# A change to a kernel

A Trainium2 kernel in raw Bass. Each change is traced through the code before it is run; then its result is given, and at the end why.

## The inputs

The reference program's inputs, by name, type and shape:

~~~text
L0_attn_x: float32 [2, 1024, 128]
L0_attn_time_mix_k: float32 [1, 1, 128]
L0_attn_time_mix_v: float32 [1, 1, 128]
L0_attn_time_mix_r: float32 [1, 1, 128]
L0_attn_time_decay: float32 [128]
L0_attn_time_first: float32 [128]
L0_attn_Wk: float32 [128, 128]
L0_attn_Wv: float32 [128, 128]
L0_attn_Wr: float32 [128, 128]
L0_attn_Wo: float32 [128, 128]
L0_ffn_Ws: float32 [128, 8]
L0_ffn_bs: float32 [8]
L0_ffn_Wg: float32 [8, 128, 344]
L0_ffn_Wu: float32 [8, 128, 344]
L0_ffn_Wd: float32 [8, 344, 128]
L1_attn_Wq: float32 [128, 128]
L1_attn_Wk: float32 [128, 128]
L1_attn_Wv: float32 [128, 128]
L1_attn_Wg: float32 [128, 128]
L1_attn_Wo: float32 [128, 128]
L1_attn_gn_w: float32 [128]
L1_attn_gn_b: float32 [128]
L1_ffn_rw1: float32 [128, 128]
L1_ffn_rb1: float32 [128]
L1_ffn_rw2: float32 [128, 8]
L1_ffn_rb2: float32 [8]
L1_ffn_we1: float32 [8, 128, 512]
L1_ffn_be1: float32 [8, 512]
L1_ffn_we2: float32 [8, 512, 128]
L1_ffn_be2: float32 [8, 128]
~~~

## The kernel

This version passes the check below. Parts that the changes do not touch are left out, as marked.

~~~python
from contextlib import ExitStack
import numpy as np
import concourse.bass as bass
from concourse import mybir
F32 = mybir.dt.float32
F32R = mybir.dt.float32r
BF16 = mybir.dt.bfloat16
I32 = mybir.dt.int32
ALU = mybir.AluOpType
ACT = mybir.ActivationFunctionType
AX = mybir.AxisListType
P = 128
NB, S = 2, 1024
T = NB * S
NT = S // P
HALF = 512
NH = S // HALF
HT = HALF // P
E, K = 8, 2
# ... lines 20 to 22 left out
WE = [W0, W1]
# ... lines 24 to 27 left out
GRP = 4
NSB = GRP * -(-(K * S // P + E - 1) // GRP)
NS = NB * NSB
NG = NS // GRP
BODY = 2 * GRP
# ... lines 33 to 40 stand in the diff
NCH = S // P
EPS = 1e-5
BETWEEN = [(4, 1, {"sum": 2, "square": 3, "var": 4, "tr": NCH - 2}),
           (5, 0, {"square": 0, "var": 0, "tr": 1, "z": 2, "logits": 3, "pick": 4, "count": 4, "slots": 5, "tanh": 5})]
RSQRT_MAGIC = float(0x5F3759DF)
MIX, DECAY, FIRST, RB1 = 0, 3, 4, 5
WS = 6
BS = WS + 2 * E
NCOL = BS + 2 * E
K_ID, K_BLOCK, K_GQ, K_GK = (P * i for i in range(4))
K_TIE = 4 * P
K_SEG = K_TIE + E * E
# ... lines 53 to 56 left out
K_QUAD = K_G128 + 1
K_PART = K_QUAD + 4
NCONST = K_PART + 3
B_TRI, B_ONE, B_SEL = 0, P, 2 * P
NBC = B_SEL + E * P
M_MIX, M_O, M_QK, M_VG, M_RO, M_R1 = 0, 3 * P, 4 * P, 8 * P, 10 * P, 11 * P
NSQ = 12 * P
NBIAS = F1 + P
class Steps:
    def __init__(self, sem, names):
        self.sem, self.names = sem, list(names)
    def done(self, rnd, name):
        return rnd * len(self.names) + (self.names.index(name) + 1)
# ... lines 70 to 77 left out
def build_block(nc, x_in, w0_in, w1_in, cols_in, sq_in, gn_in, const_in, bconst_in, bias_in, rope_in, decay_in, out):
    ctx = ExitStack()
    with ctx:
        def sb(name, shape, dt=F32):
            return ctx.enter_context(nc.sbuf_tensor(name, shape, dt))
        def sem(name):
            return ctx.enter_context(nc.semaphore(name))
        xs_dram = [nc.dram_tensor(f"slots_in{b}", [NSB * P, P], F32).ap() for b in range(NB)]
# ... lines 86 to 88 left out
        colv = sb("colv", [P, NCOL])
        sq = sb("sq", [P, NSQ])
        const = sb("const", [P, NCONST])
        bconst = sb("bconst", [P, NBC], BF16)
        bparts = sb("bparts", [P, NBIAS], BF16)
# ... lines 94 to 101 left out
        beats = sb("beats", [P, 2, NT * E * E])
# ... lines 103 to 125 left out
        ys = sb("ys", [P, 2, GRP, P])
        yg = sb("yg", [P, K, NT, P])
        AR = 9344
        arena = sb("arena", [P, AR])
# ... lines 130 to 133 left out
            cursor[0] += n
            assert cursor[0] <= AR
            return heads(ap, *shape) if len(shape) > 1 else ap
# ... lines 137 to 143 stand in the diff
        rw_pp, rw_aa, rw_bb = (carve(1 + S) for _ in range(3))
        rw_ex = carve(NH, 4, HALF)
        rw_th = zT[:]
        rw_t = carve(HALF)
        rw_w = carve(6, P)
        rw_v = carve(5)
# ... lines 150 to 155 left out
        r_qm = heads(beats[:, 0, :], 4, P)
# ... lines 157 to 160 left out
        r_osq = beats[:, 1, :]
        r_st = carve(3, HT * H)
        r_mean = carve(HT * H)
        bank = [ctx.enter_context(nc.psum_tensor(f"bank{i}", [P, HALF], F32)) for i in range(8)]
        up = bank[0:4]
        hT = bank[4:6]
        xT = bank[6]
        ybank = bank[7]
        ntr = bank[5:7]
# ... lines 170 to 184 stand in the diff
        added = sem("added")
        mixed = sem("mixed")
        split_hi = sem("split_hi")
# ... lines 188 to 194 stand in the diff
        NM_ACT = Steps(sem("nm_act"), [f"{s}{i}" for s in ("sq", "xnT") for i in range(NH)])
        ROUTE = ["lg", "gt", "eq", "tie", "beat", "rank", "sel", "pick0", "pick1", "picked", "two", "gap",
                 "cnt", "pre", "sum", "tile127", "tiles_i", "tiles", "end", "start", "before", "base", "slot", "mine",
                 "pos", "idx", "ended", "owner", "te", "w0", "w1"]
        RT_PE = [Steps(sem("rt0_pe"), ["logits", "count"]), Steps(sem("rt1_pe"), ["z0", "z1", "logits", "count"])]
        RT_ACT = [Steps(sem("rt0_act"), ["tanh"]), Steps(sem("rt1_act"), ["z0", "z1", "tanh"])]
        RT_DVE = [Steps(sem("rt0_dve"), ROUTE), Steps(sem("rt1_dve"), ["res0", "res1"] + ROUTE)]
        ADDS = ["a0"] + [s for t in range(1, NT) for s in (f"a{t}", f"b{t - 1}")] + [f"b{NT - 1}"]
        ADD_DVE = Steps(sem("add_dve"), ADDS)
        ADD_POOL = Steps(sem("add_pool"), [f"{n}{s}_{i}" for i in range(NH) for n in "mx" for s in range(K)])
# ... lines 205 to 220 left out
        RW_SET = Steps(sem("rw_set"), [f"omm{i}" for i in range(3)] + [f"w{i}" for i in range(6)]
                       + ["neg", "pp0", "aa0", "bb0"])
        RW_EXP = Steps(sem("rw_exp"), ["exp"])
        RW_EXPS = Steps(sem("rw_exps"), [f"exp{i}" for i in range(NH)])
# ... lines 225 to 236 stand in the diff
                         + [f"cross{c}", f"kv{c}"]
                         + ([f"tr{c + 1}"] if c + 1 < NCH else []) + ([f"proj{c + 2}"] if c + 2 < NCH else [])]
                      + [f"out{NCH - 1}_{q}" for q in range(4)])
        RO_PE = Steps(sem("ro_pe"), [s for i in range(NH) for s in (f"oT{i}", f"o{i}")])
        KT = [f"kT{{0}}_{q}" for q in range(4)] + ["qgT{0}"]
        RE_ACT = Steps(sem("re_act"), ["v0", "gate0"] + [s.format(0) for s in KT] + ["v1", "gate1"]
# ... lines 243 to 247 left out
        RO_ACT = Steps(sem("ro_act"), ["oc1", "sq1"] + [f"oT{i}" for i in range(NH)])
        GN = [["sum", "cen"], ["var", "eps", "guess"] + NEWTON, ["norm", "gw"], ["gb", "og"]]
        ROPE = ["t1_", "t2_", "qk", "qg", "kg"]
        RE_DVE = Steps(sem("re_dve"), [f"{s}0" for s in ROPE] + ["qm0"]
# ... lines 252 to 256 left out
        RO_DVE = Steps(sem("ro_dve"), [n + "_1" for part in GN for n in part] + [f"x{i}" for i in range(NH)])
# ... lines 258 to 261 left out
        def w_part(k, e, lo):
            own = w[:, 2 * e * WE[k]:2 * (e + 1) * WE[k]]
            down = own[:, 2 * WD[k]:].rearrange("p (c s d) -> p c s d", c=CH[k], s=2)[:, :, lo, :]
            return own[:, lo * WD[k]:(lo + 1) * WD[k]], down
        def w_raw(k, e):
            own = stage[k][:, e, :]
            return own[:, 0:WD[k]], heads(own[:, WD[k]:], CH[k], P)
        def group(slots, q):
            b, g = divmod(q, NG // NB)
            return slots[b].rearrange("(j p) d -> p j d", p=P)[:, g * GRP:(g + 1) * GRP, :]
# ... lines 272 to 278 left out
        def squares(f):
            return beats[:, :, :].rearrange("p a b -> p (a b)") if f in (1, 2) else zT[:]
        def norm_views(f, b, i):
            rows = slice(b * NT + i * HT, b * NT + (i + 1) * HT)
            return (xn[:, norm_slot(f, b), i * HT:(i + 1) * HT, :], x[:, rows, :],
# ... lines 284 to 286 left out
        def expert_loop(eng, first, body, rest):
            first()
# ... lines 289 to 292 left out
            rest()
        @block.sync
        def _(sp):
# ... lines 296 to 313 stand in the diff
                for q in range(NG + 4):
                    if q >= 4:
                        i = q - 4
                        sp.wait_ge(ex.y_copied, GRP // 2 * (vq + i + 1) + 1)
                        sp.dma_start(group(ys_dram, i), ys[:, i % 2, :, :]).then_inc(ex.st_ys[i % 2], 16)
                    if q < NG:
                        sp.wait_ge(scattered, NB * n + q // (NG // NB) + 1)
                        if q >= 2:
                            sp.wait_ge(ex.xT_ready, vq + q - 1)
                        sp.dma_start(xs[:, q % 2, :, :], group(xs_dram, q)).then_inc(ld_xs[q % 2], 16)
            experts(0)
            sp.wait_ge(mixed, NB)
            for e in range(E):
                sp.dma_start(stage[1][:, e, :], w1_in[e, :, :]).then_inc(ld_w[e], 16)
# ... lines 328 to 330 left out
            for b in range(NB):
                sp.wait_ge(added, NB * SUB[5] + b + 1)
                sp.dma_start(out[:, b * NT:(b + 1) * NT, :], x[:, b * NT:(b + 1) * NT, :]).then_inc(st_out, 16)
            sp.wait_ge(st_out, 16 * NB)
        @block.tensor
        def _(pe):
# ... lines 337 to 339 left out
            def after(steps, rnd, name):
                pe.wait_ge(steps.sem, steps.done(rnd, name))
            def norm(f, b):
                for i in range(NH):
                    norm_half(f, b, i, ntr[i])
            def norm_half(f, b, i, to):
                after(NORM, norm_round(f, b), f"xn{i}")
                for t in range(HT):
                    last = nc.tensor.transpose(to[:, t * P:(t + 1) * P], xn[:, norm_slot(f, b), i * HT + t, :], ident)
                last.then_inc(NM_PE.sem, 1)
            def route(f, b):
                route_logits(f, b)
                route_count(f, b, rbank)
            def route_logits(f, b):
                if KIND[f] == 1:
                    after(NM_ACT, norm_round(f, b), f"xnT{NH - 1}")
                    for i in range(NH):
                        route_hidden(f, b, i, zbank[i])
                route_scores(f, b, rbank)
# ... lines 359 to 361 left out
            def route_scores(f, b, to):
# ... lines 363 to 365 left out
                src = (xnT[:, 1:1 + S], zT)[k]
                for t in range(NT):
                    if k == 1 and t % HT == 0:
                        after(RT_ACT[1], CALL[f] * NB + b, f"z{t // HT}")
                    last = mm(to[:, t * E:(t + 1) * E], src[:, t * P:(t + 1) * P],
                              colv[:, WS + k * E:WS + (k + 1) * E], start=True, stop=True)
                last.then_inc(RT_PE[k].sem, 1)
            def route_count(f, b, to):
                k = KIND[f]
                after(RT_DVE[k], CALL[f] * NB + b, "sel")
                mm(to[:, 64:128], bconst[:, B_TRI:B_TRI + P], sel[:], start=True, stop=True)
                mm(to[:, 128:192], bconst[:, B_ONE:B_ONE + P], sel[:], start=True, stop=True).then_inc(RT_PE[k].sem, 1)
            def experts(f):
# ... lines 379 to 385 left out
                def transpose_in(q, i, passes):
                    pe.wait_ge(ld_xs[i], 16 * (SUB[f] * NR + passes))
                    for t in range(GRP):
                        last = nc.tensor.transpose(xT[:, t * P:(t + 1) * P], xs[:, i, t, :], ident)
                    last.then_inc(ex.xT_ready, 1)
                def project_up(j, i, e, q):
# ... lines 392 to 406 left out
                    for po, s in parts:
                        last = mm(po, lo, w_of(k, e, s, n), start=False, stop=True)
                    last.then_inc(ex.up_ready, 1)
                def transpose_h(j, i):
                    pe.wait_ge(ex.h_done, v0 + (j + 1 + 2))
                    pe.wait_ge(ex.lo_ready, v0 + (j + 1))
                    for c in range(ch):
                        last = nc.tensor.transpose(hT[i % 2][:, c * P:(c + 1) * P], h[:, i % 2, c * P:(c + 1) * P], ident)
                    last.then_inc(ex.hT_ready, 1)
                def project_down(j, i, e, pair):
# ... lines 417 to 421 left out
                    for c in range(ch):
# ... lines 423 to 425 left out
                        last = mm(y[:, 0:P], lo, w_of(k, e, s, P), start=False, stop=(c == ch - 1), skip_group_check=True)
                    if k == 1:
                        last = mm(y[:, 0:P], bconst[:, bass.ds(e * P + B_SEL, P)], bparts[:, F1:NBIAS], start=False, stop=True,
                                  skip_group_check=True)
                    last.then_inc(ex.down_done, 1)
                def first():
                    after(RT_DVE[k], CALL[f] * NB + NB - 1, "te")
                    if CALL[f] == 0:
                        pe.wait_ge(split_lo, 2 * (k + 1) * E)
# ... lines 435 to 451 left out
                            transpose_in(q + 1, 0, r + 2)
                def rest():
                    transpose_h(NS - 1, BODY - 1)
# ... lines 455 to 463 stand in the diff
                        elif b and s == "r":
                            after(RW_ACT, b - 1, f"th{i}")
                        elif b:
                            after(RW_DVE, b - 1, f"n2{i}")
                        po = bank[first + i][:]
                        mm(po, rw_w[:, 2 * j, :], xnT[:, 1 + i * HALF:1 + (i + 1) * HALF], start=True, stop=False)
                        mm(po, rw_w[:, 2 * j + 1, :], xnT[:, i * HALF:(i + 1) * HALF], start=False, stop=True)\
                            .then_inc(RW_PE.sem, 1)
            def rwkv_out(b):
                for i in range(NH):
                    after(RW_DVE, b, f"rwkv{i}")
                    for t in range(HT):
                        last = mm(bank[6 + i][:, t * P:(t + 1) * P], rw_ex[:, i, 0, t * P:(t + 1) * P], sq[:, M_O:M_O + P],
                                  start=True, stop=True)
                    last.then_inc(RW_OUT.sem, 1)
            o = bank[7]
            def project(b, c):
# ... lines 481 to 487 left out
                mm(bank[1][:, 0:2 * P], xt, sq[:, M_VG:M_VG + 2 * P], start=True, stop=True).then_inc(RE_PE.sem, 1)
            def transpose(b, c):
                after(RE_DVE, b, f"kg{c}")
                for j, src in enumerate((r_qk[:, c % 2, 0:P], r_qk[:, c % 2, P:2 * P], r_qkg[:, c % 2, 0:P])):
                    last = nc.tensor.transpose(bank[2][:, j * P:(j + 1) * P], src, ident)
                last.then_inc(RE_PE.sem, 1)
            def within(b, c, q):
                after(RE_DVE, b, f"A{c}_{q}")
                for hd in range(4 * q, 4 * q + 4):
                    at = (c % HT) * P + hd * DH
                    last = mm(o[:, at:at + DH], r_A[:, c % 2, hd * P:(hd + 1) * P],
                              r_v[:, c % 3, hd * DH:(hd + 1) * DH],
                              start=False, stop=(hd == H - 1), skip_group_check=True)
                last.then_inc(RE_PE.sem, 1)
# ... lines 502 to 549 left out
            def between_left(b, c):
# ... lines 551 to 556 left out
                if c == at.get("logits"):
                    after(RT_DVE[1], v, "lg")
                if c == at.get("count"):
                    after(RT_DVE[1], v, "pre")
            def retention_end(b):
                for i in range(NH):
                    after(RE_DVE if i == 0 else RO_DVE, b, f"og_{i}")
                    for t in range(HT):
                        last = nc.tensor.transpose(bank[3][:, t * P:(t + 1) * P], r_og[:, i, t * P:(t + 1) * P], ident)
                    last.then_inc(RO_PE.sem, 1)
                    after(RO_ACT, b, f"oT{i}")
                    for t in range(HT):
                        last = mm(bank[5 + i][:, t * P:(t + 1) * P], r_ogT[:, i, t * P:(t + 1) * P], sq[:, M_RO:M_RO + P],
                                  start=True, stop=True)
                    last.then_inc(RO_PE.sem, 1)
                after(RO_DVE, b, f"x{NH - 1}")
# ... lines 573 to 595 stand in the diff
            for b in range(NB):
                norm(3, b)
                route(3, b)
            experts(3)
            norm(4, 0)
# ... lines 601 to 606 left out
            norm(5, 1)
            route(5, 1)
            experts(5)
        @block.scalar
        def _(act):
            def after(steps, rnd, name):
                act.wait_ge(steps.sem, steps.done(rnd, name))
            def run(dst, src, func, steps, **kw):
                nc.scalar.activation(dst, src, func, **kw).then_inc(steps.sem, 1)
            def split_weights(k, es):
                for e in es:
                    act.wait_ge(ld_w[e], 16 * (k + 1))
                    for dst, src in zip(w_part(k, e, 0), w_raw(k, e)):
                        nc.scalar.activation(dst, src, ACT.Copy).then_inc(split_hi, 1)
            def norm(f, b):
                norm_squares(f, b)
                norm_copy(f, b)
# ... lines 624 to 634 left out
            def route(f, b):
                route_hidden(f, b)
                route_weights(f, b)
# ... lines 638 to 644 left out
            def route_weights(f, b):
                k = KIND[f]
                v = CALL[f] * NB + b
                after(RT_DVE[k], v, "gap")
                run(gap[:, 1, :], gap[:, 0, :], ACT.Tanh, RT_ACT[k], scale=0.5)
            def experts(f):
# ... lines 651 to 671 left out
                def first():
# ... lines 673 to 736 left out
            def between(b, c):
# ... lines 738 to 745 left out
                if c == at.get("tanh"):
                    route_weights(f_next, b_next)
            def retention_end(b):
                square(b, 1)
                for i in range(NH):
# ... lines 751 to 764 stand in the diff
            rwkv_gate(0)
            norm(1, 1)
            rwkv_gate(1)
# ... lines 768 to 771 left out
            route(2, 0)
            norm(2, 1)
            route(2, 1)
# ... lines 775 to 783 stand in the diff
            experts(3)
            norm_copy(4, 0)
            retention_start(0)
# ... lines 787 to 791 left out
            norm(5, 1)
            route(5, 1)
            experts(5)
        @block.gpsimd
        def _(pool):
# ... lines 797 to 809 stand in the diff
                            .then_inc(scatter, 16)
                pool.wait_ge(scatter, 16 * K * NT * (NB * SUB[f] + b + 1))
                pool.sem_inc(scattered, 1)
            def gather_row(f, b):
                n = NB * SUB[f] + b
                for i in range(2):
                    pool.wait_ge(EX[KIND[f]].st_ys[i], 16 * (CALL[f] * NG // 2 + (b + 1) * NG // NB // 2 + 1))
# ... lines 817 to 821 left out
            def add(f, b):
                n, v = NB * SUB[f] + b, POOL_ADDS.index((f, b))
                after(RT_DVE[KIND[f]], CALL[f] * NB + b, "w1")
                if KIND[f] == 1:
                    after(RT_DVE[1], CALL[f] * NB + b, "res1")
                for i in range(NH):
                    tiles_of = slice(i * HT, (i + 1) * HT)
                    _, row, _, _, _, _ = norm_views(f, b, i)
                    for t in range(i * HT, (i + 1) * HT):
                        pool.wait_ge(gathered[t], 16 * K * (n + 1))
                    for s in range(K):
                        y = yg[:, s, tiles_of, :]
                        nc.gpsimd.tensor_tensor(y, y, per_token(cw[:, b, s, tiles_of]), ALU.mult).then_inc(ADD_POOL.sem, 1)
                    for s in range(K):
                        after(ADD_POOL, v, f"x0_{i}" if s else f"m1_{i}")
                        nc.gpsimd.tensor_tensor(row, row, yg[:, s, tiles_of, :], ALU.add).then_inc(ADD_POOL.sem, 1)
                after(ADD_POOL, v, f"x1_{NH - 1}")
                pool.sem_inc(added, 1)
            def norm(f, b):
                n = norm_round(f, b)
                var, y, t = (stat[:, a, :] for a in range(1, 4))
                def step(ins):
                    ins.then_inc(NORM.sem, 1)
                last = "guess"
                for i in range(3):
                    after(NORM, n, last)
                    step(nc.gpsimd.tensor_tensor(t, y, y, ALU.mult))
                    after(NORM, n, f"newton{i}a")
                    step(nc.gpsimd.tensor_tensor(t, t, var, ALU.mult))
                    after(NORM, n, f"newton{i}b")
                    step(nc.gpsimd.tensor_scalar(t, t, -0.5, 1.5, ALU.mult, ALU.add))
                    after(NORM, n, f"newton{i}c")
                    step(nc.gpsimd.tensor_tensor(y, y, t, ALU.mult))
                    last = f"newton{i}d"
                after(NORM, n, last)
                for i in range(NH):
                    dst, _, _, _, root, _ = norm_views(f, b, i)
                    step(nc.gpsimd.tensor_tensor(dst, dst, per_token(root), ALU.mult))
            def rwkv_denominators(b):
                for i in range(NH):
                    den, e1, e2 = (rw_ex[:, i, a, :] for a in range(1, 4))
                    after(RW_DVE, b, f"bb{i}")
# ... lines 864 to 879 stand in the diff
            add(2, 0)
            gather_row(2, 1)
# ... lines 882 to 887 left out
            norm(4, 1)
            norm(5, 0)
# ... lines 890 to 895 left out
        def _(dve):
            V = nc.vector
            def after(steps, rnd, name):
                dve.wait_ge(steps.sem, steps.done(rnd, name))
            def split_weights(k, es):
                for e in es:
                    for i, (dst, src, hi) in enumerate(zip(w_part(k, e, 1), w_raw(k, e), w_part(k, e, 0))):
                        dve.wait_ge(split_hi, 2 * (k * E + e) + i + 1)
                        V.tensor_tensor(dst, src, hi.bitcast(F32), ALU.subtract).then_inc(split_lo, 1)
# ... lines 905 to 907 left out
            def newton(steps, r, var, y, t, tag=""):
                last = "guess"
                for i in range(3):
# ... lines 911 to 916 left out
                    last = f"newton{i}d"
                after(steps, r, last + tag)
            def norm(f, b):
                norm_centred(f, b)
                norm_vars(f, b)
                norm_scaled(f, b)
# ... lines 923 to 927 left out
            def norm_scaled(f, b):
                norm_root(f, b)
                for i in range(NH):
                    norm_scale(f, b, i)
# ... lines 932 to 934 left out
            def norm_centre(f, b, i):
# ... lines 936 to 941 left out
                dst, src, total, _, _, _ = norm_views(f, b, i)
                V.scalar_tensor_tensor(dst, per_token(total), -1.0 / P, src, ALU.mult, ALU.add).then_inc(NORM.sem, 1)
            def norm_root(f, b):
                newton(NORM, norm_round(f, b), stat[:, 1, :], stat[:, 2, :], stat[:, 3, :])
            def norm_scale(f, b, i):
                after(NORM, norm_round(f, b), f"newton2d")
                dst, _, _, _, y, _ = norm_views(f, b, i)
                V.tensor_tensor(dst, dst, per_token(y), ALU.mult).then_inc(NORM.sem, 1)
            def norm_sum(f, b, i):
# ... lines 951 to 955 left out
                _, src, total, _, _, _ = norm_views(f, b, i)
                V.tensor_reduce(total, src, AX.X, ALU.add).then_inc(NORM.sem, 1)
# ... lines 958 to 966 left out
            def route(f, b):
                route_pick(f, b, rbank)
                route_slots(f, b, rbank)
                route_part(f, b, rbank, "weights")
            def route_pick(f, b, src):
                if KIND[f] == 1:
                    route_part(f, b, src, "res0")
                    route_part(f, b, src, "res1")
                for part in ("gt", "eq", "tie", "beat", "rank", "sel"):
                    route_part(f, b, src, part)
                route_part(f, b, src, "two")
            def route_slots(f, b, src):
                for part in ("cnt", "tiles", "end", "slot", "idx", "te"):
                    route_part(f, b, src, part)
# ... lines 981 to 989 left out
            def route_part(f, b, src, part):
# ... lines 991 to 996 left out
                def step(ins):
                    ins.then_inc(R.sem, 1)
# ... lines 999 to 1084 left out
            def experts(f):
# ... lines 1086 to 1088 left out
                def split_x(q, i):
                    dve.wait_ge(ex.xhi_ready, vq + (q + 1))
                    V.tensor_tensor(xT_lo[:, i, :], xT[:], xT_hi[:, i, :].bitcast(F32), ALU.subtract).then_inc(ex.xlo_ready, 1)
# ... lines 1092 to 1096 left out
                def split_h(j, i):
                    dve.wait_ge(ex.hi_ready, v0 + (j + 1))
                    V.tensor_tensor(hT_lo[:, i % HR, 0:ch * P], hT[i % 2][:, 0:ch * P], hT_hi[:, i % HR, 0:ch * P].bitcast(F32),
                                    ALU.subtract).then_inc(ex.lo_ready, 1)
# ... lines 1101 to 1107 left out
                def first():
# ... lines 1109 to 1127 left out
                expert_loop(dve, first, body, rest)
            def add_experts(f, b):
                n, v = NB * SUB[f] + b, DVE_ADDS.index((f, b))
                def add(s, t):
                    row = x[:, b * NT + t, :]
                    V.scalar_tensor_tensor(row, yg[:, s, t, :], cw[:, b, s, t:t + 1], row, ALU.mult, ALU.add)\
                        .then_inc(ADD_DVE.sem, 1)
                for t in range(NT):
                    dve.wait_ge(gathered[t], 16 * K * (n + 1))
                    add(0, t)
                    if t:
                        after(ADD_DVE, v, f"a{t - 1}")
                        add(1, t - 1)
                after(ADD_DVE, v, f"a{NT - 1}")
# ... lines 1142 to 1162 stand in the diff
            def rwkv_step(ins):
                ins.then_inc(RW_DVE.sem, 1)
            def rwkv_exponents(b, i):
                step = rwkv_step
# ... lines 1167 to 1172 stand in the diff
                    after(RW_DVE, b, f"e2{i - 1}")
                step(V.tensor_tensor_scan(pp1, w.to_broadcast([P, HALF]), k, start, ALU.add, ALU.max))
                after(RW_DVE, b, f"pp{i}")
                step(V.scalar_tensor_tensor(e1b, pp0, w, pp1, ALU.add, ALU.subtract))
                step(V.tensor_tensor(e2b, k, pp1, ALU.subtract))
                step(V.scalar_tensor_tensor(rw_t, k, u, pp0, ALU.add, ALU.max))
                after(RW_DVE, b, f"p{i}")
                step(V.tensor_tensor(e1, pp0, rw_t, ALU.subtract))
                step(V.scalar_tensor_tensor(e2, k, u, rw_t, ALU.add, ALU.subtract))
            def rwkv_sums(b, i):
                step = rwkv_step
                e1b, e2b, e1, e2 = (rw_ex[:, i, a, :] for a in range(4))
                num = e1b
                v = bank[2 + i][:]
                aa0, aa1, aa_start = rwkv_halves(rw_aa, i)
                _, bb1, bb_start = rwkv_halves(rw_bb, i)
                after(RW_EXPS, b, f"exp{i}")
                after(RW_PE, b, f"v{i}")
                after(RW_DVE, b, f"num{i - 1}" if i else f"e2{NH - 1}")
                step(V.tensor_tensor(rw_t, e2b, v, ALU.mult))
                after(RW_DVE, b, f"kv{i}")
                step(V.tensor_tensor_scan(aa1, e1b, rw_t, aa_start, ALU.mult, ALU.add))
                step(V.tensor_tensor_scan(bb1, e1b, e2b, bb_start, ALU.mult, ALU.add))
                after(RW_DVE, b, f"bb{i}")
                step(V.tensor_tensor(num, e1, aa0, ALU.mult))
                step(V.tensor_tensor(rw_t, e2, v, ALU.mult))
                after(RW_DVE, b, f"n2{i}")
                step(V.tensor_tensor(num, num, rw_t, ALU.add))
# ... lines 1201 to 1213 stand in the diff
                after(RW_DVE, b, f"wkv{i}")
# ... lines 1215 to 1227 stand in the diff
            def rotate(b, c):
                step = re_step
                after(RE_PE, b, f"proj{c}")
                for i, dst in enumerate((r_t1, r_t2)):
                    table = rope[:, i, c, :].unsqueeze(1).to_broadcast([P, 2 * H, DH])
                    step(V.tensor_tensor(heads(dst, 2 * H, DH), heads(bank[0][:, i * 2 * P:(i + 1) * 2 * P], 2 * H, DH),
# ... lines 1234 to 1238 left out
                step(V.tensor_tensor(qkg[:, 0:P], qk[:, 0:P], const[:, K_GQ:K_GQ + P], ALU.mult))
                step(V.tensor_tensor(qkg[:, P:2 * P], qk[:, P:2 * P], const[:, K_GK:K_GK + P], ALU.mult))
            def mask(b, c):
                after(RE_ACT, b, f"qgT{c}")
                re_step(V.tensor_tensor(r_qm, bank[2][:, 0:P].unsqueeze(1).to_broadcast([P, 4, P]),
                                        const[:, K_QMASK:K_QMASK + 4].unsqueeze(2).to_broadcast([P, 4, P]), ALU.mult))
            def head_norm(b, i, part):
# ... lines 1246 to 1249 left out
                def step(ins):
                    ins.then_inc(D.sem, 1)
# ... lines 1252 to 1291 left out
            def retention(b):
                step = re_step
                for c in range(NCH):
# ... lines 1295 to 1306 left out
                    step(V.scalar_tensor_tensor(r_S, r_S, const[:, K_G128:K_G128 + 1], r_kv, ALU.mult, ALU.add))
# ... lines 1308 to 1315 left out
            def retention_end(b):
                for i in range(NH):
                    after(RO_PE, b, f"o{i}")
                    rows = slice(b * NT + i * HT, b * NT + (i + 1) * HT)
                    V.tensor_tensor(x[:, rows, :], x[:, rows, :], heads(bank[5 + i][:], HT, P), ALU.add)\
# ... lines 1321 to 1387 stand in the diff
            experts(3)
            norm_scaled(4, 0)
            dve.wait_ge(ld_ret, 16 * 3)
# ... lines 1391 to 1398 left out
            route_part(5, 0, ntr[1], "weights")
            retention_end(1)
            norm(5, 1)
            route(5, 1)
            experts(5)
            add_experts(5, 1)
def constants():
# ... lines 1406 to 1409 left out
    const = np.zeros((P, NCONST), f32)
# ... lines 1411 to 1415 left out
    const[:, K_SEG:K_SEG + E * NT] = np.tile(np.arange(NT) > 0, E)
# ... lines 1417 to 1422 left out
    bconst = np.zeros((P, NBC), f32)
# ... lines 1424 to 1442 left out
def kernel(**inputs):
# ... lines 1444 to 1465 left out
    const, bconst, decay, rope = constants()
# ... lines 1467 to 1475 left out
~~~

## The check

Each version is built for the chip and then run in the instruction-level simulator with its race detector on. The run must end, and the outputs must be finite and agree with the reference within bounds. A version can fail by a data race, a semaphore race, a deadlock, NaN or inf, wrong values, a read of memory that it has not written, or a refusal by the build. The simulator fills memory that was never written with NaN and refuses most reads of bytes that still belong to an earlier tile.

## Change 1, to the kernel above

~~~diff
--- before.py
+++ after.py
@@ -33,8 +33,8 @@
 NR = NS // BODY
 NEXT = {0: 1, 2: 3, 3: 4}
 AHEAD = {"sum": 3, "centre": 4, "square": 5, "var": 6}
-POOL_ADDS = [(0, 0), (0, 1), (2, 0), (3, 0), (3, 1), (5, 0)]
-DVE_ADDS = [(2, 1), (5, 1)]
+POOL_ADDS = [(0, 0), (2, 0), (3, 0), (3, 1), (5, 0)]
+DVE_ADDS = [(0, 1), (2, 1), (5, 1)]
 HR = 4
 LAG = 3
 H, DH = 16, 8
@@ -137,7 +137,7 @@
         stage = [carve(E, W0)]
         start = yg[:, :, :, :].rearrange("p a b c -> p (a b c)")
         bconst_raw, bias_raw = start[:, 0:NBC], start[:, NBC:NBC + NBIAS]
-        bias_part = beats[:, 0, 0:NBIAS // 2].bitcast(BF16)
+        bias_part = start[:, 0:NBIAS // 2].bitcast(BF16)
         cursor[0] = 0
         stage.append(carve(E, W1))
         cursor[0] = 0
@@ -170,15 +170,18 @@
         rbank = bank[4]
         zbank = bank[0:2]
         score = bank[3:7]
-        ld_x = sem("ld_x")
-        ld_small = sem("ld_small")
+        ld_x = [sem(f"ld_x{b}") for b in range(NB)]
+        ld_const = sem("ld_const")
+        ld_bconst = sem("ld_bconst")
+        ld_bias = sem("ld_bias")
+        ld_sq = sem("ld_sq")
         ld_ret = sem("ld_ret")
         ld_w = [sem(f"ld_w{e}") for e in range(E)]
         ld_xs = [sem(f"ld_xs{i}") for i in range(2)]
         st_out = sem("st_out")
         zero_made = sem("zero_made")
         zero_kept = sem("zero_kept")
-        st_zero = sem("st_zero")
+        st_zero = [sem(f"st_zero{b}") for b in range(NB)]
         scatter = sem("scatter")
         scattered = sem("scattered")
         gathered = [sem(f"gathered{t}") for t in range(NT)]
@@ -188,7 +191,7 @@
         split_lo = sem("split_lo")
         ret_zero = sem("ret_zero")
         NEWTON = [f"newton{i}{s}" for i in range(3) for s in "abcd"]
-        SET_DVE = Steps(sem("set_dve"), ["bconst", "p1", "r1", "b1", "p2", "r2", "b2", "p3", "b3"])
+        SETUP = Steps(sem("setup"), ["bconst", "p1", "r1", "b1", "p2", "r2", "m2", "b2", "p3", "m3", "b3"])
         NORM = Steps(sem("nm_dve"), [f"{s}{i}" for s in ("sum", "cen", "var") for i in range(NH)]
                    + ["eps", "guess"] + NEWTON + [f"xn{i}" for i in range(NH)])
         NM_PE = Steps(sem("nm_pe"), [f"tr{i}" for i in range(NH)])
@@ -225,12 +228,12 @@
         RW_PE = Steps(sem("rw_pe"), [f"{s}{i}" for s in "krv" for i in range(NH)])
         RW_OUT = Steps(sem("rw_out"), [f"o{i}" for i in range(NH)])
         RW_POOL = Steps(sem("rw_pool"), [f"{s}{i}" for i in range(NH) for s in ("d1", "den")])
-        RW_DEN = Steps(sem("rw_den"), RW_POOL.names)
         RW_ACT = Steps(sem("rw_act"), [f"th{i}" for i in range(NH)])
         RW_DVE = Steps(sem("rw_dve"), [f"{s}{i}" for i in range(NH) for s in ("pp", "e1b", "e2b", "p", "e1", "e2")]
                        + [f"{s}{i}" for i in range(NH) for s in
                           ("kv", "aa", "bb", "n1", "n2", "num")]
-                       + [f"{s}{i}" for i in range(NH) for s in ("rec", "wkv", "rwkv")] + [f"x{i}" for i in range(NH)])
+                       + [f"{s}{i}" for i in range(NH) for s in ("rec", "wkv", "rwkv")])
+        RW_ADD = Steps(sem("rw_add"), [f"x{i}" for i in range(NH)])
         RE_PE = Steps(sem("re_pe"), ["proj0", "tr0", "proj1"]
                       + [s for c in range(NCH) for s in
                          [s for q in range(4) for s in [f"sc{c}_{q}"] + ([f"out{c - 1}_{q}"] if c else [])]
@@ -296,18 +299,27 @@
             for k in range(2):
                 for i in range(2):
                     sp.sem_inc(EX[k].st_ys[i], 16)
-            sp.dma_start(x[:, :, :], x_in).then_inc(ld_x, 16)
-            for dst, src in ((const, const_in), (colv, cols_in), (bconst_raw, bconst_in), (bias_raw, bias_in),
-                             (sq, sq_in)):
-                sp.dma_start(dst[:, :], src).then_inc(ld_small, 16)
+            def load_x(b):
+                rows = slice(b * NT, (b + 1) * NT)
+                sp.dma_start(x[:, rows, :], x_in[:, rows, :]).then_inc(ld_x[b], 16)
+            def zero(b):
+                for q in range(b * NG // NB, (b + 1) * NG // NB):
+                    sp.dma_start(group(xs_dram, q), ys[:, q % 2, :, :]).then_inc(st_zero[b], 16)
+            load_x(0)
+            sp.dma_start(const[:, :], const_in).then_inc(ld_const, 16)
+            sp.dma_start(colv[:, :], cols_in).then_inc(ld_const, 16)
+            sp.dma_start(bconst_raw, bconst_in).then_inc(ld_bconst, 16)
+            load_x(1)
+            sp.dma_start(bias_raw, bias_in).then_inc(ld_bias, 16)
+            sp.wait_ge(zero_made, 1)
+            zero(0)
             for e in range(E):
                 sp.dma_start(stage[0][:, e, :], w0_in[e, :, :]).then_inc(ld_w[e], 16)
+            zero(1)
+            sp.dma_start(sq[:, :], sq_in).then_inc(ld_sq, 16)
             sp.dma_start(gn[:], gn_in).then_inc(ld_ret, 16)
             sp.dma_start(decay[:], decay_in).then_inc(ld_ret, 16)
             sp.dma_start(rope[:, :, :, :], rope_in).then_inc(ld_ret, 16)
-            sp.wait_ge(zero_made, 1)
-            for q in range(NG):
-                sp.dma_start(group(xs_dram, q), ys[:, q % 2, :, :]).then_inc(st_zero, 16)
             def experts(f):
                 k = KIND[f]
                 ex, vq, n = EX[k], CALL[f] * NG, SUB[f]
@@ -455,9 +467,9 @@
                     for i in range(LAG):
                         project_down(NS - LAG + i, BODY - LAG + i, owner_of(BODY - LAG + i), (NS - LAG + i) // 2)
                 expert_loop(pe, first, body, rest)
-            def rwkv_in(b):
+            def rwkv_in(b, which):
                 after(NM_ACT, norm_round(1, b), f"xnT{NH - 1}")
-                for s, j, first in (("k", 0, 0), ("r", 2, 4), ("v", 1, 2)):
+                for s, j, first in which:
                     for i in range(NH):
                         if b and s == "k":
                             after(RW_DVE, b - 1, f"e2{i}")
@@ -573,23 +585,29 @@
             for k in range(2):
                 pe.sem_inc(EX[k].hT_ready, 2)
                 pe.sem_inc(EX[k].down_done, HR)
-            pe.wait_ge(ld_small, 16 * 5)
-            for b in range(NB):
-                norm(0, b)
-                route(0, b)
+            pe.wait_ge(ld_const, 16 * 2)
+            norm(0, 0)
+            route_logits(0, 0)
+            norm(0, 1)
+            after(SETUP, 0, "bconst")
+            route_count(0, 0, rbank)
+            after(RT_DVE[0], 0, "pre")
+            route(0, 1)
             experts(0)
             norm(1, 0)
             after(RW_SET, 0, "bb0")
-            rwkv_in(0)
+            keys, others = [("k", 0, 0)], [("r", 2, 4), ("v", 1, 2)]
+            rwkv_in(0, keys + others)
             after(RW_ACT, 0, f"th{NH - 1}")
             norm(1, 1)
-            rwkv_in(1)
+            rwkv_in(1, keys)
             rwkv_out(0)
+            rwkv_in(1, others)
             after(RW_ACT, 1, f"th{NH - 1}")
             norm(2, 0)
             route(2, 0)
             rwkv_out(1)
-            after(RW_DVE, 1, f"x{NH - 1}")
+            after(RW_ADD, 1, f"x{NH - 1}")
             norm(2, 1)
             route(2, 1)
             experts(2)
@@ -751,14 +769,15 @@
                     after(RO_PE, b, f"oT{i}")
                     run(r_ogT[:, i, :], bank[3][:], ACT.Copy, RO_ACT)
             act.sem_inc(EX[1].h_done, 2)
-            act.wait_ge(ld_small, 16 * 5)
+            act.wait_ge(ld_const, 16 * 2)
             for b in range(NB):
                 norm(0, b)
-                route(0, b)
+            for b in range(NB):
                 split_weights(0, range(b * E // NB, (b + 1) * E // NB))
+                route_weights(0, b)
+            act.wait_ge(split_lo, 2 * E)
+            nc.scalar.activation(rw_v[:, 3:4], colv[:, DECAY:DECAY + 1], ACT.Exp).then_inc(RW_EXP.sem, 1)
             experts(0)
-            after(RW_SET, 0, "omm2")
-            nc.scalar.activation(rw_v[:, 3:4], colv[:, DECAY:DECAY + 1], ACT.Exp).then_inc(RW_EXP.sem, 1)
             norm_copy(1, 0)
             rwkv_exp(0, 0)
             rwkv_exp(0, 1)
@@ -775,9 +794,9 @@
             experts(2)
             act.wait_ge(EX[0].down_done, 2 * NS + HR)
             norm_copy(3, 0)
-            split_weights(1, range(E // 2))
+            split_weights(1, range(E // 4))
             route_hidden(3, 0)
-            split_weights(1, range(E // 2, E))
+            split_weights(1, range(E // 4, E))
             route_weights(3, 0)
             norm(3, 1)
             route(3, 1)
@@ -797,13 +816,55 @@
             nc.gpsimd.memset(ys[:, :, :, :], 0.0).then_inc(zero_made, 1)
             nc.gpsimd.memset(xnT[:, 0:1], 0.0).then_inc(zero_kept, 1)
             nc.gpsimd.memset(h[:, :, :], 0.0).then_inc(zero_kept, 1)
-            pool.wait_ge(st_zero, 16 * NG)
             def after(steps, rnd, name):
                 pool.wait_ge(steps.sem, steps.done(rnd, name))
+            def bias_setup():
+                def step(ins):
+                    ins.then_inc(SETUP.sem, 1)
+                pool.wait_ge(ld_bconst, 16)
+                step(nc.gpsimd.tensor_copy(bconst[:], bconst_raw))
+                pool.wait_ge(ld_const, 16 * 2)
+                pool.wait_ge(ld_bias, 16)
+                last = "bconst"
+                for i in range(3):
+                    after(SETUP, 0, last)
+                    step(nc.gpsimd.tensor_copy(bias_part, bias_raw))
+                    after(SETUP, 0, f"p{i + 1}")
+                    if i < 2:
+                        step(nc.gpsimd.tensor_tensor(bias_raw, bias_raw, bias_part, ALU.subtract))
+                        after(SETUP, 0, f"r{i + 1}")
+                    own = const[:, K_PART + i:K_PART + i + 1]
+                    if i == 0:
+                        step(nc.gpsimd.tensor_scalar(bparts[:], bias_part, own, None, ALU.mult))
+                    else:
+                        step(nc.gpsimd.tensor_scalar(bias_part, bias_part, own, None, ALU.mult))
+                        after(SETUP, 0, f"m{i + 1}")
+                        step(nc.gpsimd.tensor_tensor(bparts[:], bparts[:], bias_part, ALU.add))
+                    last = f"b{i + 1}"
+                after(SETUP, 0, last)
+            def rwkv_setup():
+                def step(ins):
+                    ins.then_inc(RW_SET.sem, 1)
+                pool.wait_ge(split_lo, 2 * E)
+                pool.wait_ge(ld_sq, 16)
+                for j in range(3):
+                    step(nc.gpsimd.tensor_scalar(rw_v[:, j:j + 1], colv[:, MIX + j:MIX + j + 1], -1.0, 1.0, ALU.mult, ALU.add))
+                after(RW_SET, 0, "omm2")
+                for j in range(3):
+                    w = sq[:, M_MIX + j * P:M_MIX + (j + 1) * P]
+                    step(nc.gpsimd.tensor_scalar(rw_w[:, 2 * j, :], w, colv[:, MIX + j:MIX + j + 1], None, ALU.mult))
+                    step(nc.gpsimd.tensor_scalar(rw_w[:, 2 * j + 1, :], w, rw_v[:, j:j + 1], None, ALU.mult))
+                after(RW_EXP, 0, "exp")
+                step(nc.gpsimd.tensor_scalar(rw_v[:, 4:5], rw_v[:, 3:4], -1.0, None, ALU.mult))
+                for buf, value in ((rw_pp, -1e30), (rw_aa, 0.0), (rw_bb, 0.0)):
+                    step(nc.gpsimd.memset(buf[:, 0:1], value))
+                after(RW_SET, 0, "bb0")
             def offset(b, s, t):
                 return bass.IndirectOffsetOnAxis(idx[:, b, s * NT + t:s * NT + t + 1], 0)
             def scatter_row(f, b):
                 after(RT_DVE[KIND[f]], CALL[f] * NB + b, "idx")
+                if f == 0:
+                    pool.wait_ge(st_zero[b], 16 * NG // NB)
                 for s in range(K):
                     for t in range(NT):
                         pool.indirect_dma_start(xs_dram[b], offset(b, s, t), xn[:, norm_slot(f, b), t, :], None)\
@@ -864,16 +925,16 @@
                     nc.gpsimd.tensor_tensor(den, e1, rw_bb[:, i * HALF:(i + 1) * HALF], ALU.mult).then_inc(RW_POOL.sem, 1)
                     after(RW_POOL, b, f"d1{i}")
                     nc.gpsimd.tensor_tensor(den, den, e2, ALU.add).then_inc(RW_POOL.sem, 1)
+            bias_setup()
             scatter_row(0, 0)
             scatter_row(0, 1)
+            rwkv_setup()
             gather_row(0, 0)
             add(0, 0)
-            norm(1, 0)
             gather_row(0, 1)
-            add(0, 1)
             rwkv_denominators(0)
-            norm(1, 1)
             norm(2, 0)
+            rwkv_denominators(1)
             scatter_row(2, 0)
             scatter_row(2, 1)
             gather_row(2, 0)
@@ -1142,21 +1203,6 @@
                 add(1, NT - 1)
                 after(ADD_DVE, v, f"b{NT - 1}")
                 dve.sem_inc(added, 1)
-            def rwkv_setup():
-                def step(ins):
-                    ins.then_inc(RW_SET.sem, 1)
-                for j in range(3):
-                    step(V.tensor_scalar(rw_v[:, j:j + 1], colv[:, MIX + j:MIX + j + 1], -1.0, 1.0, ALU.mult, ALU.add))
-                after(RW_SET, 0, "omm2")
-                for j in range(3):
-                    w = sq[:, M_MIX + j * P:M_MIX + (j + 1) * P]
-                    step(V.tensor_scalar(rw_w[:, 2 * j, :], w, colv[:, MIX + j:MIX + j + 1], None, ALU.mult))
-                    step(V.tensor_scalar(rw_w[:, 2 * j + 1, :], w, rw_v[:, j:j + 1], None, ALU.mult))
-                after(RW_EXP, 0, "exp")
-                step(V.tensor_scalar(rw_v[:, 4:5], rw_v[:, 3:4], -1.0, None, ALU.mult))
-                for buf, value in ((rw_pp, -1e30), (rw_aa, 0.0), (rw_bb, 0.0)):
-                    step(V.memset(buf[:, 0:1], value))
-                after(RW_SET, 0, "bb0")
             def rwkv_halves(buf, i):
                 s = i * HALF
                 return buf[:, s:s + HALF], buf[:, s + 1:s + 1 + HALF], buf[:, s:s + 1]
@@ -1167,6 +1213,9 @@
                 w, u = rw_v[:, 4:5], colv[:, FIRST:FIRST + 1]
                 e1b, e2b, e1, e2 = (rw_ex[:, i, a, :] for a in range(4))
                 k = bank[i][:]
+                after(RW_SET, 0, "bb0")
+                if b:
+                    after(RW_OUT, b - 1, f"o{i}")
                 pp0, pp1, start = rwkv_halves(rw_pp, i)
                 after(RW_PE, b, f"k{i}")
                 if i:
@@ -1201,13 +1250,7 @@
             def rwkv_out(b, i):
                 step = rwkv_step
                 wkv, den, e1, e2 = (rw_ex[:, i, a, :] for a in range(4))
-                if b:
-                    V.tensor_tensor(den, e1, rwkv_halves(rw_bb, i)[0], ALU.mult).then_inc(RW_DEN.sem, 1)
-                    after(RW_DEN, 0, f"d1{i}")
-                    V.tensor_tensor(den, den, e2, ALU.add).then_inc(RW_DEN.sem, 1)
-                    after(RW_DEN, 0, f"den{i}")
-                else:
-                    after(RW_POOL, 0, f"den{i}")
+                after(RW_POOL, b, f"den{i}")
                 step(V.reciprocal(den, den))
                 after(RW_DVE, b, f"rec{i}")
                 step(V.tensor_tensor(wkv, wkv, den, ALU.mult))
@@ -1215,13 +1258,14 @@
                 after(RW_ACT, b, f"th{i}")
                 step(V.scalar_tensor_tensor(wkv, rw_th[:, i * HALF:(i + 1) * HALF], 1.0, wkv, ALU.add, ALU.mult))
             def rwkv_add(b):
-                step = rwkv_step
+                def step(ins):
+                    ins.then_inc(RW_ADD.sem, 1)
                 for i in range(NH):
                     after(RW_OUT, b, f"o{i}")
                     rows = slice(b * NT + i * HT, b * NT + (i + 1) * HT)
                     step(V.scalar_tensor_tensor(x[:, rows, :], heads(bank[6 + i][:], HT, P), 0.5, x[:, rows, :],
                                                 ALU.mult, ALU.add))
-                after(RW_DVE, b, f"x{NH - 1}")
+                after(RW_ADD, b, f"x{NH - 1}")
                 dve.sem_inc(mixed, 1)
             def re_step(ins):
                 ins.then_inc(RE_DVE.sem, 1)
@@ -1321,67 +1365,54 @@
                         .then_inc(RO_DVE.sem, 1)
                 after(RO_DVE, b, f"x{NH - 1}")
                 dve.sem_inc(mixed, 1)
-            def bias_setup():
-                def step(ins):
-                    ins.then_inc(SET_DVE.sem, 1)
-                step(V.tensor_copy(bconst[:], bconst_raw))
-                last = None
-                for i in range(3):
-                    if last:
-                        after(SET_DVE, 0, last)
-                    step(V.tensor_copy(bias_part, bias_raw))
-                    after(SET_DVE, 0, f"p{i + 1}")
-                    if i < 2:
-                        step(V.tensor_tensor(bias_raw, bias_raw, bias_part, ALU.subtract))
-                        last = f"b{i + 1}"
-                    own = const[:, K_PART + i:K_PART + i + 1]
-                    if i == 0:
-                        step(V.tensor_scalar(bparts[:], bias_part, own, None, ALU.mult))
-                    else:
-                        step(V.scalar_tensor_tensor(bparts[:], bias_part, own, bparts[:], ALU.mult, ALU.add))
-                after(SET_DVE, 0, "b3")
             dve.sem_inc(EX[0].h_done, 2)
             for k in range(2):
                 dve.sem_inc(EX[k].lo_ready, 2)
                 dve.sem_inc(EX[k].y_copied, 1)
-            dve.wait_ge(ld_x, 16)
-            dve.wait_ge(ld_small, 16 * 5)
-            bias_setup()
+            dve.wait_ge(ld_const, 16 * 2)
             dve.wait_ge(zero_kept, 2)
             for b in range(NB):
+                dve.wait_ge(ld_x[b], 16)
                 norm(0, b)
-                route(0, b)
+            for b in range(NB):
+                route_pick(0, b, rbank)
+                route_slots(0, b, rbank)
                 split_weights(0, range(b * E // NB, (b + 1) * E // NB))
+                route_part(0, b, rbank, "weights")
             experts(0)
-            rwkv_setup()
+            norm_scaled(1, 0)
             for i in range(NH):
                 rwkv_exponents(0, i)
             for i in range(NH):
                 rwkv_sums(0, i)
+            add_experts(0, 1)
             norm_centred(1, 1)
             rwkv_out(0, 0)
             norm_vars(1, 1)
+            norm_scaled(1, 1)
             rwkv_out(0, 1)
+            rwkv_exponents(1, 0)
+            rwkv_exponents(1, 1)
             rwkv_add(0)
             norm_centred(2, 0)
-            rwkv_exponents(1, 0)
+            rwkv_sums(1, 0)
             norm_vars(2, 0)
-            rwkv_exponents(1, 1)
+            rwkv_sums(1, 1)
             route_pick(2, 0, rbank)
-            rwkv_sums(1, 0)
+            rwkv_out(1, 0)
             route_slots(2, 0, rbank)
-            rwkv_sums(1, 1)
+            rwkv_out(1, 1)
             route_part(2, 0, rbank, "weights")
-            rwkv_out(1, 0)
-            rwkv_out(1, 1)
             rwkv_add(1)
             norm(2, 1)
             route(2, 1)
             experts(2)
             norm_scaled(3, 0)
-            split_weights(1, range(E // 2))
-            route(3, 0)
-            split_weights(1, range(E // 2, E))
+            split_weights(1, range(E // 4))
+            route_pick(3, 0, rbank)
+            route_slots(3, 0, rbank)
+            split_weights(1, range(E // 4, E))
+            route_part(3, 0, rbank, "weights")
             add_experts(2, 1)
             norm(3, 1)
             route(3, 1)
~~~

### Trace

1. Hunks in order.
 - `POOL_ADDS`/`DVE_ADDS`: add (0, 1) goes from GpSimd to VectorE.
 - `bias_part` moves from `beats` to `start`, that is `yg`.
 - `ld_x`, `ld_small` and `st_zero` are split; `SET_DVE` becomes `SETUP`, with `m2`, `m3`.
 - `RW_DEN` goes; the `x` steps leave `RW_DVE` for `RW_ADD`.
 - SP: loads reordered; zeroing of `xs_dram` split by batch, `zero(1)` after the weights.
 - PE: `rwkv_in` takes `which`; start and RWKV order change.
 - ACT: both norms first, `RW_EXP` before `experts(0)`, w1 split at `E // 4`.
 - Pool: gains `bias_setup`, `rwkv_setup`, `rwkv_denominators(1)`; loses norms (1, 0) and (1, 1); waits for zeroing inside `scatter_row`.
 - DVE: setups removed; norm, route and RWKV order changes.

2. `bias_part` overlays `bconst_raw`. NBC = 2·128 + 8·128 = 1280 floats. The old view fitted in `beats[:, 0, :]`, 8·64 = 512 floats, so NBIAS // 2 ≤ 512. It stays below `bias_raw`, which starts at 1280. `p1` overwrites `bconst_raw` only after `after(SETUP, 0, "bconst")`. The trips issue bconst, p1, r1, b1, p2, r2, m2, b2, p3, m3, b3, exactly the list. Each dependent step waits, as the Trainium skill's GPSIMD page asks only across cores. Operands are SBUF, legal for GpSimd. Gathers into `yg` come later on Pool, behind `b3`.

3. Does PE read `bconst` or `bparts` early? `route_count(0, 0)` follows `after(SETUP, 0, "bconst")`. `bparts` is used in experts, whose `transpose_in` waits on `ld_xs`; that load waits on `scattered`, incremented by Pool after the `b3` wait. Closed.

4. The start on PE, ACT and DVE. PE runs logits of batch 0 before the batch 1 transposes; matmuls complete in program order, so `NM_PE` of round 1 implies `xnT` was read. Count 0 goes to columns 64:192 of bank 4; `after(RT_DVE[0], 0, "pre")` precedes batch 1 logits. DVE emits ROUTE in list order for each batch, with the weight split between "te" and "w0". ACT splits weights 0..3, waits on gap 0, splits 4..7, waits on gap 1; DVE waits for those in the same order. `route_part(0, 0, rbank, "weights")` precedes the next pick, so `gap` is free again. No cycle.

5. `rwkv_setup` on Pool writes the arena while `stage[0]` may be live. `pool.wait_ge(split_lo, 2 * E)` is 16, after all DVE subtracts, each behind an ACT copy; ACT makes the same wait before writing `rw_v[:, 3:4]`. `ld_sq` covers `sq`. Pool waits on `RW_EXP`, issued by ACT before `experts(0)`, so no deadlock. The 13 `RW_SET` steps match their issue order.

6. Add (0, 1) on DVE: v = 0, n = 1, and `gathered[t]` is awaited at 16·2·2 = 64. The `added` increments run (0, 0) on Pool, then (0, 1) on DVE after gathers issued behind the Pool add. `norm_centred(1, 1)` follows on DVE. The next overwrite of `yg`, `gather_row(2, 0)`, needs expert outputs of sublayer 2, after DVE's routing. Closed.

7. RWKV batch 1. `RW_DVE` now has 12 + 12 + 6 = 30 names; exponents, sums, outs keep that order per batch. `rwkv_exponents(1, i)` overwrites `rw_ex` after `RW_OUT` o{i}, so PE has read it. Keys of batch 1 go to banks 0 and 1 behind e2{i}; gates to 4 and 5 behind th{i}; values to 2 and 3 behind n2{i}. The batch 1 gate matmuls come after `rwkv_out(0)`, so `rw_th` is not overwritten while DVE still reads it. Bank 6 is transposed into by `norm(2, 0)` only after xn, which follows `rwkv_add(0)`.

8. Can Pool stall DVE here? Pool runs `norm(2, 0)` before `rwkv_denominators(1)`; it needs `norm_vars(2, 0)`, which DVE issues before `rwkv_out(1, 0)`. ACT lines 768 to 771 are left out; squares wait on the centring that DVE issues before `rwkv_sums(1, 0)`. No cycle is visible.

9. Zeroing. NSB = 4·ceil(23/4) = 24, NS = 48, NG = 12. Each `st_zero[b]` gets six DMAs, 96, and `16 * NG // NB` = 96. The scatter into `xs_dram[b]` is therefore ordered after its zeros. But the source is SBUF: `sp.dma_start(group(xs_dram, q), ys[:, q % 2, :, :])`. The same `ys` later takes expert outputs. What orders the reads of `zero(1)`, q = 6..11, before the first writes of `ys`?

10. Before the change, `pool.wait_ge(st_zero, 16 * NG)` was 192 and stood before every scatter, hence before every `scattered`. Now `scatter_row(0, 0)` waits on `st_zero[0]` only and then raises `scattered` to 1. SP for q = 0..5 waits for `scattered` ≥ 0 + q // 6 + 1 = 1. Groups 0 and 1 load, PE transposes them on `ld_xs`, and group 0 reaches `ys[:, 0]`. `st_zero[1]` is awaited only in `scatter_row(0, 1)`, which raises `scattered` to 2; that value is first asked for at q = 6, long after group 0's outputs. PE's "te" and `split_lo` waits carry the DVE and `ld_w` clocks, not `st_zero[1]`.

11. Other possible closures: the `st_ys` semaphores were preset by `sp.sem_inc(EX[k].st_ys[i], 16)`, so a wait on them says nothing of the zeroing. The copy into `ys` stands in left-out lines, but `st_zero` changed from one semaphore to a list, and no unchanged line names it consistently. SP issues `zero(1)` before the xs loads, but issue is not completion. The Trainium skill's DMA page does say that, in one queue of one SDMA engine, a later descriptor's completion means an earlier one has finished reading; both transfers span 128 partitions. That may protect the chip, but the same page names the completion semaphore as the ordering an author has, and here none is waited on.

12. The remaining hunk: `split_weights(1, range(E // 4))` is 2 experts, then 6, on both ACT and DVE; `split_hi` counts stay in order. Closed.

13. The counts, step lists, bank reuse and Pool setups hold. The weak place is `ys`: the `zero(1)` reads and the first expert outputs of batch 0 have no semaphore path between them, since `scattered` = 1 no longer implies all zero stores are done. A detector that orders DMAs only by awaited semaphores reports a data race there; one that credits queue order for reads would let it pass. The forecast is a data race on `ys`, with a pass as the close alternative.

Verdict before the run: it fails with a data race (chance of passing: 46 in 100).

### Result

The version passed the check.

## Why change 1 passed

A near version failed with a data race:

~~~text
RaceCondition: Single-core race (core 0)
WRITE(arena) without proper synchronization with prior op READ(arena) which is PE instruction #837, but this WRITE is only synchronized with PE instructions through #834.
Prior Instruction I-2226 :  PE Matmult wait:S[rw_dve]>=27 out=[dt.float32@bank6_set:[[512, 128], [1, 128]]] in=[dt.float32@sq_set+384:[[1536, 128], [1, 128]], dt.float32@arena_set+3075:[[9344, 128], [1, 128]]] start_tensor_calc=True stop_tensor_calc=True tile_size=(128, 128) tile_position=(0, 0) 
[cut]
~~~

From that version to this one:

~~~diff
--- before.py
+++ after.py
@@ -1215,4 +1215,6 @@
                 k = bank[i][:]
                 after(RW_SET, 0, "bb0")
+                if b:
+                    after(RW_OUT, b - 1, f"o{i}")
                 pp0, pp1, start = rwkv_halves(rw_pp, i)
                 after(RW_PE, b, f"k{i}")
~~~

Change 1 moves `rwkv_exponents(1, 0)` and `rwkv_exponents(1, 1)` ahead of `rwkv_add(0)`. In the kernel before it, `rwkv_add(0)` waited on `RW_OUT` first, so batch 1 could not overwrite `rw_ex` before PE had read batch 0. The added `if b: after(RW_OUT, b - 1, f"o{i}")` replaces that wait.

The near version lacks only those two lines. Its message fits: the PE read waits for `rw_dve` ≥ 27, which is 24 + 3, `rwkv0`. It reads `sq_set+384`, which is `M_O`, and `arena_set+3075`, just past three buffers of 1025, so `rw_ex[:, 0, 0, ...]`. That is the first matmul of `rwkv_out(0)`.

Without the wait DVE has only `after(RW_PE, b, f"k{i}")`. Batch 1's two key halves take four matmuls before #837, 833 to 836, so `k0` ends at #834, the instruction named. The write is likely `e1b`; its operand is cut.

The wait cannot deadlock: DVE issues `rwkv_out(0, 0)` and `rwkv_out(0, 1)` first. The rule, a write ordered after the last reader, comes from the message.

For `ys`, a likely protection is queue order: the xs loads follow `zero(1)` on SP's queue, and `ld_xs` gates PE. The Trainium skill's DMA page says that, within one queue of one SDMA engine, earlier reads are finished then. No run isolates this.

On a chip. No chip run of this version is shown, and a pass in the simulator leaves that open.

The trace in hindsight. Step 13 went wrong, on the ground laid in step 11. Step 10 is true as it stands: no wait on `st_zero[1]` precedes group 0's outputs. Step 11 then stated the page's rule that a later descriptor's completion means an earlier one in that queue has finished reading, and set it aside because no semaphore of the zeroing itself was awaited.

The hazard is a write after a DMA read, the one case that rule covers. The printed code has the chain: SP issues `zero(1)` before `sp.dma_start(xs[:, q % 2, :, :], group(xs_dram, q)).then_inc(ld_xs[q % 2], 16)`, both span 128 partitions, and PE waits with `pe.wait_ge(ld_xs[i], ...)` before any expert result. Whether the checker credits precisely this chain is likely, not shown.

Step 7 did name the true risk and its closing wait, correctly, but step 13 ranked `ys` above it. The counts in steps 2, 5, 6, 7 and 9 recount correctly.

To carry over. When work on a reused buffer is moved ahead of a step that waited for its reader, check that a wait for that reader moves with it. For a buffer that an earlier DMA only reads, check whether an awaited later DMA on the same queue and engines already shows that the reading is finished.
